# A change to a kernel

A Trainium2 kernel in raw Bass. Each change is traced through the code before it is run; then its result is given, and at the end why.

## The inputs

The reference program's inputs, by name, type and shape:

~~~text
x: float32 [6250, 160]
src: int32 [200000]
dst: int32 [200000]
edge_attr_10: float32 [200000, 10]
edge_attr_4: float32 [200000, 4]
edge_attr_64: float32 [200000, 64]
node_vec1: float32 [6250, 1]
node_vec1_n2: float32 [6250, 1]
node_vec1_n3: float32 [6250, 1]
L0_gnn_Ws_sc_a: float32 [64, 64]
L0_gnn_Wv_sc_a: float32 [32, 32]
L0_gnn_Ws_sc_c: float32 [64, 64]
L0_gnn_Wv_sc_c: float32 [32, 32]
L0_gnn_Ws_l1_a: float32 [64, 64]
L0_gnn_Wv_l1_a: float32 [32, 32]
L0_gnn_Ws_l1_c: float32 [64, 64]
L0_gnn_Wv_l1_c: float32 [32, 32]
L0_gnn_W_fc1: float32 [10, 100]
L0_gnn_W_fc2: float32 [100, 192]
L0_gnn_Ws_l2_a: float32 [96, 96]
L0_gnn_Wv_l2_a: float32 [96, 96]
L0_gnn_Ws_l2_c: float32 [96, 96]
L0_gnn_Wv_l2_c: float32 [96, 96]
L0_gnn_Ws_l3: float32 [96, 64]
L0_gnn_Wv_l3: float32 [96, 32]
L1_gnn_lin1_ws: float32 [64, 64]
L1_gnn_lin1_wv: float32 [32, 32]
L1_gnn_fc_w1: float32 [64, 64]
L1_gnn_fc_w2: float32 [64, 224]
L1_gnn_sc_ws: float32 [64, 96]
L1_gnn_sc_wv: float32 [32, 32]
L1_gnn_lin2_ws: float32 [96, 96]
L1_gnn_lin2_wv: float32 [128, 32]
~~~

## The kernel

This version passes the check below. Parts that the changes do not touch are left out, as marked.

~~~python
from contextlib import ExitStack
import numpy as np
import concourse.bass as bass
from concourse import mybir
F32 = mybir.dt.float32
I32 = mybir.dt.int32
ALU = mybir.AluOpType
ACT = mybir.ActivationFunctionType
P = 128
NODES, EDGES = 6250, 200000
S, V = 64, 32
V3 = 3 * V
D = V3 + S
NB0, H0 = 10, 100
NB1, H1 = 64, 64
# ... lines 16 to 19 left out
NT = TPU * UPB * NBODY
NPAD = NT * P
assert NPAD > NODES and (TPU * UPB) % 2 == 0
TPG = 4
GE = TPG * P
GPB = 4
BODIES = -(-EDGES // (GE * GPB))
G = BODIES * GPB
EPAD = G * GE
T = G * TPG
# ... lines 30 to 32 left out
GQ = 4
GP = G // GQ
# ... lines 35 to 37 left out
assert NPAD // WIN - 1 < 1 << EXTRA_BITS
WPITCH = 256
WARM_UP = 5
HALF = NT // 2
# ... lines 42 to 51 stand in the diff
R3, R2 = 1 / float(np.sqrt(3)), 1 / float(np.sqrt(2))
class Layer:
    def __init__(self, index):
        self.index = index
        self.wn = 192 if index == 0 else 256
        self.used = 320 if index == 0 else 512
        self.act_scales = 3 if index == 0 else 4
        self.tiles_per_product = 1 if index == 0 else 2
        self.kin = NB0 if index == 0 else 2 * NB1
        self.hid = H0 if index == 0 else 2 * H1
        self.group_cols = GE // self.tiles_per_product
        self.silu_scale = 1.0 if index == 0 else 1 / float(np.sqrt(NB1))
def kept_tensors(nc, ctx):
    w = {}
    for name, shape, dt in (
        ("fc1_0", [P, H0], F32), ("fc2_0", [H0, 192], F32), ("fc1_1", [P, P], F32), ("fc2_1", [P, 256], F32),
        ("node_s0", [P, 384], F32), ("node_v0", [P, 384], F32), ("node_s1", [P, 160], F32), ("node_v1", [P, 192], F32),
        ("out0", [P, 256], F32), ("out1", [P, 384], F32), ("ident", [P, P], F32), ("iota", [P, WIN], F32),
        ("attr", [P, NT, 3], F32), ("masked", [P, NT, 2], F32), ("table", [1, G, TAB], I32),
# ... lines 71 to 76 stand in the diff
    return row.rearrange("p (h n) -> p h n", n=GAP)[:, :, 0:MEAN]
def halves(row):
    return row.rearrange("p (h n) -> p h n", n=MEAN)
def at_least(engine, sem, value):
    if not (isinstance(value, int) and value <= 0):
        engine.wait_ge(sem, value)
def setup_phase(nc, d, w, sums):
    with ExitStack() as ctx:
        def sb(name, shape, dt=F32):
            return ctx.enter_context(nc.sbuf_tensor(name, shape, dt))
        def sem(name):
            return ctx.enter_context(nc.semaphore(name))
        CHUNKS = (0, 2, 6, 14, 22, 30, 40, NT)
        STORES = (0, 10, 20, 30, 40, 46, NT)
# ... lines 91 to 95 left out
        dst_by_group = sb("dst_by_group", [GP, GQ, GE], I32)
        lo_f, hi_f, span_f, extra_f, part_sum = (sb(n, [GP, GQ]) for n in ("lo_f", "hi_f", "span_f", "extra_f", "part_sum"))
        total = sb("total", [GP, 1])
        span_i, lo_i = sb("span_i", [GP, GQ], I32), sb("lo_i", [GP, GQ], I32)
# ... lines 100 to 104 left out
        dst_tile = sb("dst_tile_i", [P, T], I32)
        iota_i = sb("iota_i", [P, WIN], I32)
        h0 = sb("h0", [P, RING, D])
        ps_out = ctx.enter_context(nc.psum_tensor("ps_out", [P, 512], F32))
# ... lines 109 to 111 left out
        node_in, attr_in, weights_in, l_in = (sem(n) for n in ("node_in", "attr_in", "weights_in", "l_in"))
        x_in = [sem(f"s_x_in{c}") for c in range(len(CHUNKS) - 1)]
        dst_in, dtile_in, index_in = sem("dst_in"), sem("dtile_in"), sem("s_index_in")
        padded = sem("padded")
# ... lines 116 to 122 stand in the diff
        centre_mm, centred = sem("centre_mm"), sem("centred")
        rel_made, made = sem("rel_made"), sem("made")
        block = ctx.enter_context(nc.Block())
        SCALES = (
# ... lines 127 to 138 left out
        def _(sp):
            def load(c):
                a, b = CHUNKS[c] * P, CHUNKS[c + 1] * P
                sp.dma_start(x_v[0:V3, a:b], d["xT_v"][:, a:b]).then_inc(x_in[c], 16)
            def store(c):
                a, b = STORES[c], STORES[c + 1]
                sp.wait_ge(h_ready, b)
                at = a % RING
                for odd in range(2):
                    first, last = tile_of(a + odd), tile_of(b - 2 + odd) + 1
                    sp.dma_start(d["table0"][first * P:last * P, :].rearrange("(k p) n -> p k n", p=P),
                                 h0[:, at + odd:at + b - a:2, :]).then_inc(h_out if c else first_out, 16)
            load(0)
            sp.dma_start(w["node_v0"][:, :], d["node_v0"]).then_inc(node_in, 16)
            for c in range(1, len(CHUNKS) - 1):
                load(c)
# ... lines 155 to 174 stand in the diff
                    sp.dma_start(w["table"][:, :, :], d["tab_dram"].rearrange("(a g) c -> a g c", a=1)).then_inc(tab_in, 16)
            sp.wait_ge(first_out, 32)
            sp.wait_ge(h_out, 32 * (len(STORES) - 2))
            sp.wait_ge(tab_in, 16)
            sp.wait_ge(index_in, 16 * INDEX_BUFFERS)
        @block.gpsimd
        def _(pool):
# ... lines 182 to 188 left out
            nc.gpsimd.affine_select(out=earlier[:, :], in_=earlier[:, :], compare_op=ALU.is_ge, fill=0.0,
                                    base=-1, pattern=[[1, GP]], channel_multiplier=-1).then_inc(earlier_made, 1)
# ... lines 191 to 197 left out
        def _(act):
            def load(c):
                a, b = CHUNKS[c] * P // 2, CHUNKS[c + 1] * P // 2
                act.dma_start(x_s[:, a:b], d["xT_s"][:, a:b]).then_inc(x_in[c], 16)
            act.dma_start(w["node_s0"][:, :], d["node_s0"]).then_inc(node_in, 16)
            load(0)
            act.dma_start(w["attr"][:, :, :], d["attr"]).then_inc(attr_in, 16)
# ... lines 205 to 211 left out
            act.wait_ge(attr_in, 16)
# ... lines 213 to 217 left out
                                     scale=w["attr"][:, tile_of(k), 0:1]).then_inc(part_ready, 1)
# ... lines 219 to 229 left out
            nc.scalar.activation(w["out0"][:, 0:P].rearrange("p (k n) -> p k n", k=2)[:, :, 0:V],
                                 ps_out[:, 0:2 * V].rearrange("p (k n) -> p k n", k=2), ACT.Copy, scale=C_X).then_inc(scaled, 1)
            nc.scalar.activation(w["out0"][:, P:2 * P], ps_out[:, 2 * V:192], ACT.Copy, scale=C_X).then_inc(scaled, 1)
# ... lines 233 to 235 left out
            act.wait_ge(scaled, len(SCALES) + len(CENTRED_SCALES) + 2)
        @block.tensor
        def _(pe):
# ... lines 239 to 242 left out
            def project(k):
                if k in CHUNKS:
                    pe.wait_ge(padded, CHUNKS.index(k) + 1)
                    pe.wait_ge(x_in[CHUNKS.index(k)], 32)
# ... lines 247 to 251 left out
            def count_extras():
                pe.wait_ge(earlier_made, 1)
                pe.wait_ge(totalled, 1)
                nc.tensor.matmul(ps_before[0:GP, 0:1], earlier[:, :], total[:, :], start=True, stop=True).then_inc(counted, 1)
# ... lines 256 to 260 left out
            def fold_out0():
                pe.wait_ge(l_in, 32)
                for k in range(2):
                    nc.tensor.matmul(ps_out[:, V * k:V * k + V], l2[:, k, :], l3[:, S:S + V], start=True, stop=True)
                for k in range(2):
                    c0 = 2 * V + S * k
                    last = nc.tensor.matmul(ps_out[:, c0:c0 + S], l2[:, 2 + k, :], l3[:, 0:S], start=True, stop=True)
# ... lines 268 to 276 stand in the diff
        @block.vector
        def _(dve):
            def add_c(k):
                dve.wait_ge(part_ready, k + 1)
                nc.vector.scalar_tensor_tensor(
                    out=h0[:, k % RING, :], in0=ps_node[k % BANKS][:, D:2 * D], scalar=w["attr"][:, tile_of(k), 1:2],
                    in1=h0[:, k % RING, :], op0=ALU.mult, op1=ALU.add).then_inc(h_ready, 1)
# ... lines 284 to 325 stand in the diff
            def add_centre():
                dve.wait_ge(centre_mm, 1)
                nc.vector.tensor_tensor(w["node_v1"][:, :], w["node_v1"][:, :], ps_centre[:, 0:192], ALU.add).then_inc(centred, 1)
                nc.vector.tensor_tensor(w["node_s1"][:, :], w["node_s1"][:, :], ps_centre[:, 192:352], ALU.add).then_inc(centred, 1)
            def relative():
                dve.wait_ge(lo_in, 16)
                dve.wait_ge(dtile_in, 16)
                nc.vector.scalar_tensor_tensor(
                    out=w["dst_rel"][:, 0:T].rearrange("p (g t) -> p g t", t=TPG),
                    in0=dst_tile[:, :].rearrange("p (g t) -> p g t", t=TPG), scalar=float(NPAD - 1),
                    in1=lo_all[:, :].unsqueeze(2).broadcast_to([P, G, TPG]), op0=ALU.min, op1=ALU.subtract).then_inc(rel_made, 1)
            for c in range(len(CHUNKS) - 1):
                nc.vector.memset(x_v[V3:P, CHUNKS[c] * P:CHUNKS[c + 1] * P], 0.0).then_inc(padded, 1)
            dve.wait_ge(attr_in, 16)
            for k in range(NT):
# ... lines 341 to 369 stand in the diff
    table_dram = d[f"table{L}"]
    BASE_LOADS = 32 if L == 0 else 16
    with ExitStack() as ctx:
        def sb(name, shape, dt=F32):
            return ctx.enter_context(nc.sbuf_tensor(f"e{L}_{name}", shape, dt))
        def psum(name, shape):
            return ctx.enter_context(nc.psum_tensor(f"e{L}_{name}", shape, F32))
# ... lines 377 to 383 stand in the diff
        hidden = [sb(f"hidden{b}", [layer.hid, layer.group_cols]) for b in range(2)]
        match = [sb(f"match{j}", [P, TPG, 5, WIN]) for j in range(GPB)]
        match_x, msg_x = sb("match_x", [P, 5, WIN]), sb("msg_x", [P, layer.used])
        e_kept = [sb(f"e_kept{q}", [P, 2 * TPG, 6]) for q in range(2)]
# ... lines 388 to 391 left out
        ps_base = sum_banks[1][:, 4 * WIN:512]
        xb = sb("xb", [P, 2 * P])
        self_t = sb("self_t", [P, V3 + S1]) if L else None
# ... lines 395 to 401 stand in the diff
        gathered = [sem(f"gathered{j}") for j in range(GPB)]
        msg_done = [sem(f"msg_done{j}") for j in range(GPB)]
        hid_done, silu_done, w_done = sem("hid_done"), sem("silu_done"), sem("w_done")
        e_copied, scaled = sem("e_copied"), sem("scaled")
        matched = sem("matched")
        sum_done, added = sem("sum_done"), sem("added")
        x_rel, x_tile, x_matched, x_sum_done, x_added = (sem(n) for n in ("x_rel", "x_tile", "x_matched", "x_sum_done", "x_added"))
# ... lines 409 to 430 stand in the diff
                rows_of = bass.ds(i * P, P)
                if L == 0:
                    sp.dma_start(nodes[:, bass.ds(i, 1), :], d["x"][rows_of, :].rearrange("(k p) n -> p k n", p=P)).then_inc(base_in, 16)
                    sp.dma_start(xb[:, :], d["xT"][rows_of, :]).then_inc(base_in, 16)
                else:
                    sp.dma_start(xb[:, :], d["yT"][rows_of, :]).then_inc(base_in, 16)
# ... lines 437 to 488 stand in the diff
                g, q, e0 = GPB * i + j, j // 2, (j % 2) * TPG
                act.wait_ge(hid_done, g + 1)
# ... lines 491 to 496 stand in the diff
                for t in range(TPG):
# ... lines 498 to 509 stand in the diff
                if j % 2 == 0:
                    pe.wait_ge(inputs_in[j // 2], 16 * i + 16)
                at_least(pe, silu_done, GPB * i + j)
                n = layer.group_cols
                nc.tensor.matmul(ps_h[0:layer.hid, 0:n], w[f"fc1_{L}"][:, :], inputs[j // 2][:, (j % 2) * n:(j % 2) * n + n],
                                 start=True, stop=True).then_inc(hid_done, 1)
            def edge_weights(i, o):
                j = o % GPB
                pe.wait_ge(silu_done, GPB * i + o + 1)
                used, body = (o - 2) % GPB, i + (o - 2) // GPB
                if not (isinstance(body, int) and body < 0):
                    pe.wait_ge(msg_done[used], 16 * body + 16)
                fc2, n = w[f"fc2_{L}"], layer.wn
                for u in range(TPG // layer.tiles_per_product):
                    for h in range(layer.tiles_per_product):
                        c0, k = (u + 2 * h) * WPITCH, fc2.shape[0] // layer.tiles_per_product
                        last = nc.tensor.matmul(ps_w[j % 2][:, c0:c0 + n], hidden[j % 2][k * h:k * h + k, u * P:(u + 1) * P],
                                                fc2[k * h:k * h + k, :], start=True, stop=True)
                last.then_inc(w_done, 1)
# ... lines 529 to 563 left out
            def sum_group(i, o, with_base=False):
                g, j = GPB * i + o, o % GPB
                extras = pe.value_load(w["table"][0:1, bass.ds(g, 1), 1:2], min_val=0, max_val=NPAD // WIN - 1)
                pe.wait_ge(msg_done[j], 16 * (i + o // GPB) + 16)
                pe.wait_ge(scaled, g + 1)
                for t in range(TPG):
                    last = tile_sums(ps_sum[j % 2], msg[j % 2][:, t, :], match[j][:, t, :, :], t == 0, t == TPG - 1)
                if with_base:
                    last = base(i)
                last.then_inc(sum_done, 1)
                with pe.If(extras):
                    before = pe.value_load(w["table"][0:1, bass.ds(g, 1), 2:3], min_val=0, max_val=G * (NPAD // WIN))
                    with pe.Fori(0, extras) as x:
                        with pe.Fori(0, TPG) as t:
                            pe.wait_ge(x_matched, TPG * (before + x) + t + 1)
                            tile_sums(ps_sum[j % 2], msg_x, match_x, True, True).then_inc(x_sum_done, 1)
            if L == 0:
                pe.wait_ge(zeroed, 4)
            for j in range(GPB):
                hid(0, j)
                if j >= 1:
# ... lines 585 to 592 stand in the diff
                    hid(i, j)
                    edge_weights(i, j - 1)
                    sum_group(i, j - 2, j == 3)
            with pe.Fori(NT, BODIES) as i:
# ... lines 597 to 604 left out
        def _(dve):
            if L == 0:
                for q in range(2):
                    nc.vector.memset(inputs[q][:, :], 0.0).then_inc(zeroed, 1)
            if L == 0:
                for b in range(2):
                    nc.vector.memset(ps_sum[b], 0.0).then_inc(zeroed, 1)
            nc.vector.tensor_copy(iota, w["iota"][:, :]).then_inc(prepared, 1)
            dve.wait_ge(prepared, 1)
# ... lines 614 to 619 left out
            def window_of(g):
                both = dve.value_load(w["table"][0:1, bass.ds(g, 1), 0:1], min_val=0, max_val=(NPAD << EXTRA_BITS) - 1)
                return (nc.s_assert_within(both >> EXTRA_BITS, 0, NPAD - 1,
                                           skip_runtime_bounds_check_because="setup keeps destinations below NPAD"),
                        nc.s_assert_within(both & ((1 << EXTRA_BITS) - 1), 0, NPAD // WIN - 1,
                                           skip_runtime_bounds_check_because="a span is below NPAD"))
            def node_terms(i):
                row = nodes[:, bass.ds(i, 1), :].rearrange("p k n -> p (k n)")
                if L == 0:
                    nc.vector.scalar_tensor_tensor(out=features(row), in0=halves(ps_base[:, 0:D]), scalar=w["attr"][:, bass.ds(i, 1), 0],
                                                   in1=features(row), op0=ALU.mult, op1=ALU.add).then_inc(base_part, 1)
                    dve.wait_ge(base_part, i + 1)
                    nc.vector.scalar_tensor_tensor(out=features(row), in0=halves(ps_base[:, D:2 * D]), scalar=w["attr"][:, bass.ds(i, 1), 1],
                                                   in1=features(row), op0=ALU.mult, op1=ALU.add)
# ... lines 634 to 638 left out
            def add_group(i, o, window_at, earlier, count, with_base=False):
# ... lines 640 to 648 left out
                with dve.If(extras):
                    before = dve.value_load(w["table"][0:1, bass.ds(g, 1), 2:3], min_val=0, max_val=G * (NPAD // WIN))
                    with dve.Fori(0, extras) as x:
                        dve.wait_ge(added, g + 1)
                        nc.vector.tensor_scalar(rel_of(g), rel_of(g), -float(WIN), None, ALU.add).then_inc(x_rel, 1)
                        there = nc.s_assert_within(
                            start + (x + 1) * WIN, 0, NPAD - 1,
                            skip_runtime_bounds_check_because="extras count the whole windows up to a destination below NPAD")
                        at = sums[:, :, bass.ds(there, WIN)]
                        e0 = (j % 2) * TPG
                        with dve.Fori(0, TPG) as t:
                            done = TPG * (before + x) + t + 1
# ... lines 661 to 665 left out
                            dve.wait_ge(x_tile, done)
                            for c, e in enumerate((1, 2, 3, 0)):
                                last = nc.vector.tensor_tensor(
                                    match_x[:, c:c + 1, :], match_x[:, 4:5, :],
                                    e_kept[j // 2][:, bass.ds(t + e0, 1), e:e + 1].broadcast_to([P, 1, WIN]), ALU.mult)
                            last.then_inc(x_matched, 1)
                            dve.wait_ge(x_sum_done, done)
                            nc.vector.tensor_tensor(at, at, window, ALU.add).then_inc(x_added, 1)
                            dve.wait_ge(x_added, done)
# ... lines 675 to 677 left out
            def messages(i, j):
                g, q, e0 = GPB * i + j, j // 2, (j % 2) * TPG
                if j % 2 == 0:
                    dve.wait_ge(attr_in[q], 16 * i + 16)
                    if not (isinstance(i, int) and g == 0):
                        dve.wait_ge(msg_done[(j - 1) % GPB], 16 * (i + (j - 1) // GPB) + 16)
                    if L == 0:
                        nc.vector.tensor_copy(e_p, attr[q][:, :, :])
                    nc.vector.tensor_copy(e_kept[q][:, :, :], attr[q][:, :, :]).then_inc(e_copied, 1)
                match_group(g + AHEAD, match[(j + AHEAD) % GPB]).then_inc(matched, 1)
                if j % 2 == 0:
                    dve.wait_ge(e_copied, 2 * i + q + 1)
                r, m = rows[j], msg[j % 2]
                def comps(ap):
                    return ap.rearrange("p t (c n) -> p t c n", n=V)
                if layer.act_scales == 3:
# ... lines 694 to 700 stand in the diff
                    return wt[:, :, w0:w0 + V].unsqueeze(2).broadcast_to([P, TPG, 3, V])
                nc.vector.tensor_tensor(m[:, :, 0:128].rearrange("p t (k n) -> p t k n", k=2),
                                        wt[:, :, 0:128].rearrange("p t (k n) -> p t k n", k=2),
                                        r[:, :, 0:S].unsqueeze(2).broadcast_to([P, TPG, 2, S]), ALU.mult)
                nc.vector.tensor_tensor(comps(m[:, :, 128:224]), w_v(128), comps(r[:, :, 64:160]), ALU.mult)
                window_at = None if isinstance(g, int) and g == 0 else window_of(g - 1)
                last = nc.vector.tensor_tensor(comps(m[:, :, 224:320]), w_v(160), comps(r[:, :, 64:160]), ALU.mult)
                if L == 1:
                    nc.vector.tensor_tensor(comps(m[:, :, 320:416]), w_v(192), comps(r[:, :, 64:160]), ALU.mult)
# ... lines 710 to 715 stand in the diff
                window_at = messages(0, j)
                if j >= 1:
                    add_group(0, j - 1, window_at, matched, j + 1 + AHEAD, j == 2)
            with dve.Fori(1, NT) as i:
# ... lines 720 to 727 left out
            dve.wait_ge(added, G)
def layer0_nodes_phase(nc, d, w, sums, nodes):
    with ExitStack() as ctx:
        def sb(name, shape):
            return ctx.enter_context(nc.sbuf_tensor(f"m_{name}", shape, F32))
        def psum(name, shape):
            return ctx.enter_context(nc.psum_tensor(f"m_{name}", shape, F32))
        def sem(name):
            return ctx.enter_context(nc.semaphore(f"m_{name}"))
# ... lines 737 to 746 left out
        index_in = sem("index_in")
        yT_out = [sem(f"yT_out{u}") for u in range(RING_T // TPU)]
        h_out = [sem(f"h_out{u}") for u in range(RING_H // TPU)]
        agg_mm, y_part, y_done, statted, momented = (sem(n) for n in ("agg_mm", "y_part", "y_done", "statted", "momented"))
        eps_made, dev_done, rs_done, ars_done, tr_mm, tr_copied, next_mm, h_ready = (
            sem(n) for n in ("eps_made", "dev_done", "rs_done", "ars_done", "tr_mm", "tr_copied", "next_mm", "h_ready"))
        block = ctx.enter_context(nc.Block())
        @block.gpsimd
        def _(pool):
# ... lines 756 to 759 left out
        def _(sp):
            for k in range(INDEX_BUFFERS):
                sp.dma_start(w["index"][k][:, :], d["src"][:, STEP * k:STEP * (k + 1)]).then_inc(index_in, 16)
            def rows(name, a, b):
# ... lines 764 to 783 left out
        def _(act):
            def copy(n):
                act.wait_ge(tr_mm, n + 1)
                if n % TPU == 0 and n >= RING_T:
                    u = n // TPU
                    act.wait_ge(yT_out[u % len(yT_out)], 16 * (u // len(yT_out)))
                at_least(act, next_mm, n - RING_T + 1)
                nc.scalar.activation(yT[:, n % RING_T, :], ps_tr[n % 2][:, 0:2 * P], ACT.Copy).then_inc(tr_copied, 1)
# ... lines 792 to 812 left out
        def _(pe):
# ... lines 814 to 823 left out
            def transpose(n):
                pe.wait_ge(momented, n + 1)
                at_least(pe, tr_copied, n - 1)
                nc.tensor.transpose(ps_tr[n % 2][:, 0:P], nodes[:, n, 0:P], w["ident"][:, :])
                nc.tensor.transpose(ps_tr[n % 2][:, P:2 * P], nodes[:, n, ROW - 2 - P:ROW - 2], w["ident"][:, :]).then_inc(tr_mm, 1)
# ... lines 829 to 843 left out
        def _(dve):
# ... lines 845 to 882 left out
def layer1_nodes_phase(nc, d, w, sums, nodes):
    with ExitStack() as ctx:
        def sb(name, shape):
            return ctx.enter_context(nc.sbuf_tensor(f"f_{name}", shape, F32))
        def sem(name):
            return ctx.enter_context(nc.semaphore(f"f_{name}"))
# ... lines 889 to 893 left out
        STORES = (0, 5, 10, 15, 20, 25, 30, 35, 40, 45, 48, NT)
# ... lines 895 to 908 left out
        def _(sp):
            def rows(name, a, b):
# ... lines 911 to 920 left out
        def _(pe):
# ... lines 922 to 929 left out
        def _(act):
# ... lines 931 to 958 left out
        def _(dve):
# ... lines 960 to 964 left out
                nc.vector.scalar_tensor_tensor(out=pre[n % RING][:, :], in0=ps[n % BANKS][:, 0:O1], scalar=w["attr"][:, n, 0:1],
                                               in1=self_rows[:, n, :], op0=ALU.mult, op1=ALU.add).then_inc(pre_ready, 1)
            def gate(n):
                dve.wait_ge(acted, n + 1)
                nc.vector.scalar_tensor_tensor(
                    out=post[n % RING][:, 0:V3].rearrange("p (c n) -> p c n", n=V),
                    in0=tanh[n % RING][:, :].unsqueeze(1).broadcast_to([P, 3, V]), scalar=1.0,
                    in1=pre[n % RING][:, 0:V3].rearrange("p (c n) -> p c n", n=V), op0=ALU.add, op1=ALU.mult).then_inc(gated, 1)
# ... lines 973 to 986 left out
            def shifts(b):
                of = slice(BATCHES[b], BATCHES[b + 1])
                dve.wait_ge(rs_done, b + 1)
                nc.vector.scalar_tensor_tensor(out=shift[:, of], in0=moments_of[:, of, 0], scalar=-1.0, in1=rs[:, of],
                                               op0=ALU.mult, op1=ALU.mult).then_inc(shift_done, 1)
            nc.vector.memset(eps[:, :], EPS).then_inc(eps_made, 1)
            for turn in range(NT + SHIFTS + 1):
# ... lines 994 to 1003 left out
                if turn - RECIPROCALS in BATCHES[1:]:
                    reciprocals(BATCHES.index(turn - RECIPROCALS) - 1)
                if turn - SHIFTS in BATCHES[1:]:
                    shifts(BATCHES.index(turn - SHIFTS) - 1)
# ... lines 1008 to 1015 stand in the diff
)
SCRATCH = (
    ("table0", (NPAD, D), F32), ("table1", (NPAD, D), F32), ("yT", (NPAD, 2 * P), F32), ("self1", (NPAD, V3 + S1), F32),
    ("lo_dram", (G,), I32), ("tab_dram", (G, TAB), I32),
# ... lines 1020 to 1034 left out
def lay_out(inputs):
    a = {k: np.asarray(v) for k, v in inputs.items()}
    f = np.float32
    def padded(v, n, fill=0):
        out = np.full((n,) + v.shape[1:], fill, v.dtype)
        out[:v.shape[0]] = v
        return out
    def by_partition(v):
        return np.ascontiguousarray(np.swapaxes(v.reshape((-1, P) + v.shape[1:]), 0, 1))
# ... lines 1044 to 1055 left out
    r["xT_v"] = in_turn(xv.T)
    r["xT_s"] = np.concatenate([x[:NPAD // 2, :S].T, x[NPAD // 2:, :S].T], 0)
    xT = np.zeros((NT, P, 2, P), f)
    xT[:, 0:V3, 0] = xv.reshape(NT, P, V3).transpose(0, 2, 1)
# ... lines 1060 to 1073 stand in the diff
    r["fc1_1"] = np.zeros((P, P), f)
    r["fc1_1"][:H1, :H1] = r["fc1_1"][H1:, H1:] = L1["fc_w1"]
    fc2 = np.concatenate([L1["fc_w2"], L1["fc_w2"][:, 192:224]], 1)
    r["fc2_1"] = np.concatenate([fc2, fc2], 0)
# ... lines 1078 to 1096 left out
    for k, attr in enumerate("ac"):
# ... lines 1098 to 1111 left out
~~~

## The check

Each version is built for the chip and then run in the instruction-level simulator with its race detector on. The run must end, and the outputs must be finite and agree with the reference within bounds. A version can fail by a data race, a semaphore race, a deadlock, NaN or inf, wrong values, a read of memory that it has not written, or a refusal by the build. The simulator fills memory that was never written with NaN and refuses most reads of bytes that still belong to an earlier tile.

## Change 1, to the kernel above

~~~diff
--- before.py
+++ after.py
@@ -42,10 +42,23 @@
 GAP, ROW = 82, 164
 MEAN, VAR = 80, 81
 AHEAD = 2
-STEP = 2 * TPG
-INDEX_BUFFERS = 4
-assert BODIES % 2 == 0 and NT % 2 == 0 and INDEX_BUFFERS == 4
+HALF_BODY = 2 * TPG
+STEP = GPB * TPG
+INDEX_BUFFERS = 2
+EMPTY = (2, 1, 1, 1)
+assert 0 <= EPAD - EDGES - sum(EMPTY) * P <= (TPG - EMPTY[0]) * P
+assert BODIES % 2 == 0 and NT % 2 == 0 and INDEX_BUFFERS == 2
 GATHERED = 16 * TPG
+FIRST, SPAN = 2, 8
+SPANS = (BODIES - FIRST) // SPAN
+BATCH = 8
+PER_BODY = 4
+FETCHED, FETCHED_GROUP = (3, 7), 1
+PER_TILE = P // BATCH
+assert FIRST + SPAN * SPANS == BODIES and (NT - FIRST) % SPAN == 0 and SPAN == 2 * FETCHED[0] + 2
+assert PER_BODY * SPAN == 2 * PER_TILE
+def fetched_tile(span, which):
+    return ((FIRST + span * SPAN + FETCHED[which]) * GPB + FETCHED_GROUP) * TPG + TPG - 1
 C_S, C_X = float(np.sin(np.pi / 8)), float(np.cos(np.pi / 8))
 INV_NN = 0.25
 EPS = 1e-5
@@ -71,6 +84,7 @@
         ("dst_rel", [P, T + AHEAD * TPG], F32), ("rs", [P, NT], F32), ("ars", [P, NT], F32),
     ):
         w[name] = ctx.enter_context(nc.sbuf_tensor("k_" + name, shape, dt))
+    w["row_index"] = [ctx.enter_context(nc.sbuf_tensor(f"k_row_index{a}", [PER_TILE, BATCH], I32)) for a in range(2)]
     w["index"] = [ctx.enter_context(nc.sbuf_tensor(f"k_index{k}", [P, STEP], I32)) for k in range(INDEX_BUFFERS)]
     return w
 def features(row):
@@ -116,7 +130,7 @@
         identity, iota_made, earlier_made, zero_made, minus_made = (
             sem(n) for n in ("identity", "iota_made", "earlier_made", "zero_made", "minus_made"))
         out0_done, out0_cleared, scaled = (sem(n) for n in ("out0_done", "out0_cleared", "scaled"))
-        low, grp, totalled, counted = (sem(n) for n in ("low", "grp", "totalled", "counted"))
+        low, high, grp, totalled, counted = (sem(n) for n in ("low", "high", "grp", "totalled", "counted"))
         lo_out, lo_in, tab_out, tab_in = (sem(n) for n in ("lo_out", "lo_in", "tab_out", "tab_in"))
         node_mm, part_ready, h_ready = (sem(n) for n in ("s_node_mm", "s_part_ready", "s_h_ready"))
         first_out, h_out = sem("s_first_out"), sem("s_h_out")
@@ -155,20 +169,21 @@
             sp.dma_start(dst_by_group[:, :, :], d["dst_by_group"]).then_inc(dst_in, 16)
             for name in OTHERS:
                 sp.dma_start(w[name][:, :], d[name]).then_inc(weights_in, 16)
+            store(0)
             sp.dma_start(dst_tile[:, :], d["dst_tile"]).then_inc(dtile_in, 16)
             sp.dma_start(l2[:, :, :], d["l2"]).then_inc(l_in, 16)
             sp.dma_start(l3[:, :], d["l3"]).then_inc(l_in, 16)
             for k in range(INDEX_BUFFERS):
                 sp.dma_start(w["index"][k][:, :], d["src"][:, STEP * k:STEP * (k + 1)]).then_inc(index_in, 16)
-            for c in range(len(STORES) - 1):
+            for c in range(1, len(STORES) - 1):
                 store(c)
                 if STORES[c + 1] == 30:
-                    sp.wait_ge(low, 2)
+                    sp.wait_ge(low, GQ + 1)
                     sp.dma_start(d["lo_dram"].rearrange("(p q) -> p q", q=GQ), lo_i[:, :]).then_inc(lo_out, 16)
-                if STORES[c + 1] == 40:
                     sp.wait_ge(lo_out, 16)
                     sp.dma_start(lo_all[:, :], d["lo_dram"].rearrange("(a g) -> a g", a=1).broadcast_to([P, G])).then_inc(lo_in, 16)
-                    sp.wait_ge(grp, 12)
+                if STORES[c + 1] == 40:
+                    sp.wait_ge(grp, 11)
                     sp.dma_start(d["tab_dram"].rearrange("(p q) c -> p q c", q=GQ), entries[:, :, :]).then_inc(tab_out, 16)
                 if STORES[c + 1] == 46:
                     sp.wait_ge(tab_out, 16)
@@ -268,9 +283,9 @@
                 last.then_inc(out0_done, 1)
             for k in range(NT):
                 project(k)
-                if k == 35:
+                if k == 39:
                     count_extras()
-                if k == 41:
+                if k == 42:
                     centre()
                 if k == 44:
                     fold_out0()
@@ -284,42 +299,43 @@
             def small():
                 nc.vector.memset(w["out0"][:, :], 0.0).then_inc(out0_cleared, 1)
                 nc.vector.memset(w["dst_rel"][:, T:T + AHEAD * TPG], 0.0)
-            def lowest():
+            def lowest(q):
                 dve.wait_ge(dst_in, 16)
-                nc.vector.tensor_reduce(lo_f[:, :], dst_by_group[:, :, :], mybir.AxisListType.X, ALU.min).then_inc(low, 1)
+                nc.vector.tensor_reduce(lo_f[:, q:q + 1], dst_by_group[:, q, :], mybir.AxisListType.X, ALU.min).then_inc(low, 1)
+            def highest(q):
+                nc.vector.tensor_reduce(hi_f[:, q:q + 1], dst_by_group[:, q, :], mybir.AxisListType.X, ALU.max).then_inc(high, 1)
             def lowest_kept():
-                dve.wait_ge(low, 1)
+                dve.wait_ge(low, GQ)
                 nc.vector.tensor_scalar(lo_i[:, :], lo_f[:, :], float(NPAD - 1), None, ALU.min).then_inc(low, 1)
-            def highest():
-                nc.vector.tensor_reduce(hi_f[:, :], dst_by_group[:, :, :], mybir.AxisListType.X, ALU.max).then_inc(grp, 1)
             def spans():
-                dve.wait_ge(grp, 1)
+                dve.wait_ge(low, GQ)
+                dve.wait_ge(high, GQ)
                 nc.vector.scalar_tensor_tensor(out=span_f[:, :], in0=hi_f[:, :], scalar=float(NPAD - 1), in1=lo_f[:, :],
                                                op0=ALU.min, op1=ALU.subtract).then_inc(grp, 1)
-                dve.wait_ge(grp, 2)
+                dve.wait_ge(grp, 1)
                 nc.vector.tensor_scalar(span_i[:, :], span_f[:, :], 0.0, None, ALU.max).then_inc(grp, 1)
             def extras():
+                dve.wait_ge(grp, 2)
+                nc.vector.tensor_scalar(span_i[:, :], span_i[:, :], 3, None, ALU.arith_shift_right).then_inc(grp, 1)
                 dve.wait_ge(grp, 3)
-                nc.vector.tensor_scalar(span_i[:, :], span_i[:, :], 3, None, ALU.arith_shift_right).then_inc(grp, 1)
+                nc.vector.tensor_scalar(span_i[:, :], span_i[:, :], 205, None, ALU.mult).then_inc(grp, 1)
                 dve.wait_ge(grp, 4)
-                nc.vector.tensor_scalar(span_i[:, :], span_i[:, :], 205, None, ALU.mult).then_inc(grp, 1)
-                dve.wait_ge(grp, 5)
                 nc.vector.tensor_scalar(entries[:, :, 1], span_i[:, :], 10, None, ALU.arith_shift_right).then_inc(grp, 1)
             def totals():
-                dve.wait_ge(grp, 6)
+                dve.wait_ge(grp, 5)
                 nc.vector.tensor_copy(extra_f[:, :], entries[:, :, 1]).then_inc(grp, 1)
-                dve.wait_ge(low, 2)
+                dve.wait_ge(low, GQ + 1)
                 nc.vector.scalar_tensor_tensor(out=entries[:, :, 0], in0=lo_i[:, :], scalar=float(1 << EXTRA_BITS),
                                                in1=entries[:, :, 1], op0=ALU.mult, op1=ALU.add)
-                dve.wait_ge(grp, 7)
+                dve.wait_ge(grp, 6)
                 nc.vector.tensor_reduce(total[:, :], extra_f[:, :], mybir.AxisListType.X, ALU.add).then_inc(totalled, 1)
                 nc.vector.memset(part_sum[:, 0:1], 0.0).then_inc(grp, 1)
                 nc.vector.memset(entries[:, :, 3], 0)
             def partial(q):
-                dve.wait_ge(grp, 8 + q)
+                dve.wait_ge(grp, 7 + q)
                 nc.vector.tensor_tensor(part_sum[:, q + 1:q + 2], part_sum[:, q:q + 1], extra_f[:, q:q + 1], ALU.add).then_inc(grp, 1)
             def table_entries():
-                dve.wait_ge(grp, 11)
+                dve.wait_ge(grp, 10)
                 dve.wait_ge(counted, 1)
                 nc.vector.tensor_tensor(entries[:, :, 2], part_sum[:, :], ps_before[0:GP, 0:1].broadcast_to([GP, GQ]),
                                         ALU.add).then_inc(grp, 1)
@@ -341,29 +357,30 @@
                 add_c(k)
                 if k == 8:
                     small()
-                if k == 13:
-                    lowest()
-                if k == 17:
-                    highest()
-                if k == 25:
+                if k in (24, 25, 26, 27):
+                    lowest(k - 24)
+                if k in (28, 29, 30, 31):
+                    highest(k - 28)
+                if k == 29:
                     lowest_kept()
-                if k == 27:
+                if k == 32:
                     spans()
-                if k == 29:
+                if k == 33:
                     extras()
-                if k == 31:
+                if k == 34:
                     totals()
-                if k in (33, 34, 35):
-                    partial(k - 33)
-                if k == 38:
+                if k in (35, 36, 37):
+                    partial(k - 35)
+                if k == 39:
                     table_entries()
-                if k == 45:
+                if k == 41:
+                    relative()
+                if k == 44:
                     add_centre()
             for c in range(2):
                 nc.vector.tensor_tensor(w["masked"][:, :, c], w["attr"][:, :, c], w["attr"][:, :, 2], ALU.mult)
             dve.wait_ge(iota_made, 1)
             nc.vector.tensor_copy(w["iota"][:, :], iota_i[:, :]).then_inc(rel_made, 1)
-            relative()
             dve.wait_ge(rel_made, 2)
 def edge_phase(nc, d, w, sums, nodes, layer):
     L = layer.index
@@ -377,7 +394,7 @@
         def sem(name):
             return ctx.enter_context(nc.semaphore(f"e{L}_{name}"))
         index, dst_rel = w["index"], w["dst_rel"]
-        attr = [sb(f"attr{q}", [P, 2 * TPG, 6]) for q in range(2)]
+        attr = [sb(f"attr{q}", [P, HALF_BODY, 6]) for q in range(2)]
         inputs = [sb(f"inputs{q}", [P, 2 * layer.group_cols]) for q in range(2)]
         rows = [sb(f"rows{j}", [P, TPG, D]) for j in range(GPB)]
         msg = [sb(f"msg{b}", [P, TPG, layer.used]) for b in range(2)]
@@ -395,7 +412,11 @@
         ps_misc = psum("misc", [P, 512])
         iota = ps_misc[:, 0:WIN]
         e_p = ps_misc[:, 64:112].rearrange("p (t c) -> p t c", c=6)
-        prepared, zeroed = sem("prepared"), sem("zeroed")
+        kept_rows = [sb(f"kept_rows{a}", [P, D]) for a in range(2)]
+        row_index = w["row_index"]
+        prepared, zeroed, cleared = sem("prepared"), sem("zeroed"), sem("cleared")
+        row_index_in, row_in = ([sem(f"{name}{a}") for a in range(2)] for name in ("row_index_in", "row_in"))
+        placed = sem("placed")
         index_in = [sem(f"index_in{k}") for k in range(INDEX_BUFFERS)]
         attr_in = [sem(f"attr_in{q}") for q in range(2)]
         inputs_in = [sem(f"inputs_in{q}") for q in range(2)]
@@ -409,22 +430,22 @@
         base_in, base_part, self_ready, self_out = (
             sem(n) for n in ("base_in", "base_part", "self_ready", "self_out"))
         block = ctx.enter_context(nc.Block())
+        def input_cols(i, q):
+            cols = 2 * layer.group_cols
+            return d[f"inputs{L}"][:, bass.ds((2 * i + q) * cols, cols)]
+        def attr_cols(i, q):
+            return d["edge_attr"][:, bass.ds((2 * i + q) * HALF_BODY, HALF_BODY), :]
         @block.sync
         def _(sp):
-            def load(i, q, k):
-                later = not (isinstance(i, int) and i == 0)
-                if later:
-                    for j in (2 * q, 2 * q + 1):
-                        sp.wait_ge(gathered[j], GATHERED * i)
-                    sp.dma_start(index[k][:, :], d["src"][:, bass.ds((2 * i + q + 2) * STEP, STEP)]).then_inc(index_in[k], 32)
-                    sp.wait_ge(hid_done, GPB * i - GPB + 2 * q + 2)
-                cols = 2 * layer.group_cols
-                if L == 0 and not later:
-                    sp.wait_ge(zeroed, 2)
-                sp.dma_start(inputs[q][0:layer.kin, :], d[f"inputs{L}"][:, bass.ds((2 * i + q) * cols, cols)]).then_inc(inputs_in[q], 16)
-                if later:
-                    sp.wait_ge(sum_done, GPB * i - GPB + 2 * q + 2)
-                sp.dma_start(attr[q][:, :, :], d["edge_attr"][:, bass.ds((2 * i + q) * STEP, STEP), :]).then_inc(attr_in[q], 16)
+            def load_index(i, parity):
+                landed = [GATHERED * i - 16 * EMPTY[j] for j in range(GPB)]
+                if not isinstance(i, int):
+                    for value in landed:
+                        sp.compute_val(value)
+                    sp.wait_ge(prepared, 1)
+                for j in range(GPB):
+                    sp.wait_ge(gathered[j], landed[j])
+                sp.dma_start(index[1 - parity][:, :], d["src"][:, bass.ds((i + 1) * STEP, STEP)]).then_inc(index_in[1 - parity], 32)
             def load_base(i):
                 if not (isinstance(i, int) and i == 0):
                     sp.wait_ge(sum_done, GPB * i - GPB + 2)
@@ -437,52 +458,110 @@
             def store_self(i):
                 sp.wait_ge(self_ready, i + 1)
                 sp.dma_start(d["self1"][bass.ds(i * P, P), :], self_t[:, :]).then_inc(self_out, 16)
-            def body(i, parity, with_base):
-                for q in range(2):
-                    load(i, q, (2 * parity + q + 2) % INDEX_BUFFERS)
+            def load_row_index(which, span):
+                sp.dma_start(row_index[which][:, :], d["row_index"][:, which, bass.ds(span * BATCH, BATCH)]).then_inc(row_index_in[which], 16)
+            def fetch_rows(which, batch):
+                _, numbers = nc.values_load_multi_w_load_instructions(
+                    row_index[which][batch:batch + 1, :], engines=[sp.engine], min_val=0, max_val=NPAD - 1,
+                    skip_runtime_bounds_check_because="sources are node numbers")
+                for r in range(BATCH):
+                    p = batch * BATCH + r
+                    sp.dma_start(kept_rows[which][p:p + 1, :], table_dram[bass.ds(numbers[r], 1), :]).then_inc(row_in[which], 16)
+            def await_row_index(which, span):
+                landed = 16 * (span + 1)
+                if not isinstance(span, int):
+                    sp.compute_val(landed)
+                    sp.wait_ge(prepared, 1)
+                sp.wait_ge(row_index_in[which], landed)
+            def place_rows(span, which):
+                landed, summed = 16 * P * (span + 1), GPB * (FIRST + SPAN * span + FETCHED[which] - 1) + FETCHED_GROUP + 1
+                sp.compute_val(landed)
+                sp.compute_val(summed)
+                sp.wait_ge(prepared, 1)
+                sp.wait_ge(row_in[which], landed)
+                sp.wait_ge(sum_done, summed)
+                sp.dma_start(rows[FETCHED_GROUP][:, TPG - 1, :], kept_rows[which][:, :]).then_inc(placed, 16)
+            def fetching_body(span, position, with_base):
+                i = FIRST + SPAN * span + position
+                which, turn = ((position + 1) // PER_BODY) % 2, (position + 1) % PER_BODY
+                fetched_for = span + 1 if position == SPAN - 1 else span
+                if position not in FETCHED:
+                    sp.sem_inc(placed, 16)
+                load_index(i, position % 2)
+                if turn == 0:
+                    await_row_index(which, fetched_for)
+                fetch_rows(which, PER_BODY * turn)
+                if position in FETCHED:
+                    place_rows(span, FETCHED.index(position))
                 if with_base:
                     load_base(i)
-                if with_base and L == 1 and not (isinstance(i, int) and i == 0):
+                if with_base and L == 1:
                     store_self(i - 1)
-            for parity in range(2):
-                body(parity, parity, True)
-            with sp.Fori(1, NT // 2) as pair:
-                for parity in range(2):
-                    body(2 * pair + parity, parity, True)
+                for k in range(1, PER_BODY):
+                    fetch_rows(which, PER_BODY * turn + k)
+                if turn == PER_BODY - 1:
+                    load_row_index(which, fetched_for + 1)
+            def spans(first, last, with_base):
+                with sp.Fori(first, last) as span:
+                    for position in range(SPAN):
+                        fetching_body(span, position, with_base)
+            if L == 0:
+                sp.wait_ge(zeroed, 2)
+            for q in range(2):
+                sp.dma_start(inputs[q][0:layer.kin, :], input_cols(0, q)).then_inc(inputs_in[q], 16)
+                sp.dma_start(attr[q][:, :, :], attr_cols(0, q)).then_inc(attr_in[q], 16)
+            load_base(0)
+            for which in range(2):
+                load_row_index(which, 0)
+            sp.sem_inc(placed, 16)
+            sp.sem_inc(placed, 16)
+            load_index(1, 1)
+            load_base(1)
+            if L == 1:
+                store_self(0)
+            await_row_index(0, 0)
+            for k in range(PER_BODY):
+                fetch_rows(0, k)
+            spans(0, SPANS // 2, True)
             if L == 1:
                 store_self(NT - 1)
-            with sp.Fori(NT // 2, BODIES // 2) as pair:
-                for parity in range(2):
-                    body(2 * pair + parity, parity, False)
+            spans(SPANS // 2, SPANS, False)
+            for which in range(2):
+                sp.wait_ge(row_index_in[which], 16 * (SPANS + 1))
+            sp.wait_ge(row_in[0], 16 * (P * SPANS + PER_BODY * BATCH))
             for k in range(2):
                 sp.wait_ge(index_in[k], 16 * BODIES)
             if L == 1:
                 sp.wait_ge(self_out, 16 * NT)
         @block.gpsimd
         def _(pool):
-            def gather(count, used, parity, j):
-                k = 2 * parity + j // 2
-                if not isinstance(count, int):
+            def gather(i, position, j):
+                k = position % 2
+                started = not isinstance(i, int)
+                if started:
+                    count, summed = 16 * (i - position % 2), GPB * i + j - GPB + 1
+                    pool.compute_val(count)
+                    pool.compute_val(summed)
                     pool.wait_ge(prepared, 1)
                     pool.wait_ge(index_in[k], count)
-                    pool.wait_ge(msg_done[j], used)
-                elif parity:
-                    pool.wait_ge(msg_done[j], 16)
-                for t in range(TPG):
-                    c = (j % 2) * TPG + t
+                    pool.wait_ge(sum_done, summed)
+                elif i:
+                    pool.wait_ge(sum_done, GPB * i + j - GPB + 1)
+                fetched = started and position in FETCHED and j == FETCHED_GROUP
+                tiles = range(0 if started or i else EMPTY[j], TPG - 1 if fetched else TPG)
+                for t in tiles:
+                    c = j * TPG + t
                     pool.indirect_dma_start(
                         out=rows[j][:, t, :], out_offset=None, in_=table_dram,
                         in_offset=bass.IndirectOffsetOnAxis(ap=index[k][:, c:c + 1], axis=0),
-                    ).then_inc(gathered[j], 16)
-            for parity in range(2):
+                    ).then_inc(gathered[j], 32 if fetched and t == tiles[-1] else 16)
+            for i in range(FIRST):
                 for j in range(GPB):
-                    gather(0, 0, parity, j)
-            with pool.Fori(32, 16 * BODIES, 32) as count:
-                odd = count + 16
-                pool.compute_val(odd)
-                for parity in range(2):
+                    gather(i, i, j)
+            with pool.Fori(0, SPANS) as span:
+                for position in range(SPAN):
                     for j in range(GPB):
-                        gather(count, odd if parity else count, parity, j)
+                        gather(FIRST + SPAN * span + position, position, j)
         @block.scalar
         def _(act):
             def scale_matches(i, j):
@@ -491,6 +570,8 @@
                 at_least(act, w_done, g - 1)
                 nc.scalar.activation(hidden[j % 2][:, :], ps_h[0:layer.hid, 0:layer.group_cols], ACT.Silu,
                                      scale=layer.silu_scale).then_inc(silu_done, 1)
+                if j % 2 == 1:
+                    act.dma_start(inputs[q][0:layer.kin, :], input_cols(i + 1, q)).then_inc(inputs_in[q], 16)
                 if j % 2 == 0:
                     act.wait_ge(attr_in[q], 16 * i + 16)
                 act.wait_ge(matched, g + 1)
@@ -498,12 +579,20 @@
                     for c, e in enumerate((1, 2, 3, 0)[:layer.act_scales]):
                         last = nc.scalar.activation(match[j][:, t, c, :], match[j][:, t, 4, :], ACT.Copy,
                                                     scale=attr[q][:, e0 + t, e:e + 1])
+                    if t == 0 and j % 2 == 0 and not (isinstance(g, int) and g == 0):
+                        done = GPB * i + j
+                        act.wait_ge(scaled, done)
+                        act.wait_ge(e_copied, 2 * i + q)
+                        act.dma_start(attr[1 - q][:, :, :], attr_cols(i + q, 1 - q)).then_inc(attr_in[1 - q], 16)
                 last.then_inc(scaled, 1)
             for j in range(GPB):
                 scale_matches(0, j)
             with act.Fori(1, BODIES) as i:
                 for j in range(GPB):
                     scale_matches(i, j)
+            for q in range(2):
+                act.wait_ge(inputs_in[q], 16 * (BODIES + 1))
+                act.wait_ge(attr_in[q], 16 * (BODIES + 1 - q))
         @block.tensor
         def _(pe):
             def hid(i, j):
@@ -585,8 +674,9 @@
                     edge_weights(0, j - 1)
                 if j >= 2:
                     sum_group(0, j - 2, j == 3)
-            pe.wait_ge(silu_done, GPB)
-            for c in range(WARM_UP):
+            if L == 0:
+                pe.wait_ge(silu_done, GPB)
+            for c in range(WARM_UP if L == 0 else 0):
                 nc.tensor.matmul(ps_h[:, 0:256], w["ident"][:, :], w["fc2_1"][:, :], start=True, stop=True)
             with pe.Fori(1, NT) as i:
                 for j in range(GPB):
@@ -694,7 +784,11 @@
                     dve.wait_ge(matched, g + 1)
                     nc.vector.tensor_tensor(match[j][:, :, 3, :], e_p[:, e0:e0 + TPG, 0:1].broadcast_to([P, TPG, WIN]),
                                             match[j][:, :, 4, :], ALU.mult)
-                dve.wait_ge(gathered[j], GATHERED * i + GATHERED)
+                dve.wait_ge(gathered[j], GATHERED * i + GATHERED - 16 * EMPTY[j])
+                if isinstance(i, int):
+                    dve.wait_ge(cleared, GPB)
+                if j == FETCHED_GROUP:
+                    dve.wait_ge(placed, 16 * i + 16)
                 dve.wait_ge(w_done, g + 1)
                 wt = ps_w[j % 2][:, :].rearrange("p (t n) -> p t n", n=WPITCH)
                 def w_v(w0):
@@ -710,6 +804,8 @@
                     last = nc.vector.tensor_tensor(comps(m[:, :, 416:512]), w_v(224), comps(r[:, :, 64:160]), ALU.mult)
                 last.then_inc(msg_done[j], 16)
                 return window_at
+            for j in range(GPB):
+                nc.vector.memset(rows[j][:, 0:EMPTY[j], :], 0.0).then_inc(cleared, 1)
             for g in range(AHEAD):
                 match_group(g, match[g]).then_inc(matched, 1)
             for j in range(GPB):
@@ -1008,8 +1104,10 @@
 INPUTS = (
     ("x", (NPAD, ROW), F32), ("xT_v", (V3, NPAD), F32), ("xT_s", (P, NPAD // 2), F32), ("xT", (NPAD, 2 * P), F32),
     ("attr", (P, NT, 3), F32),
-    ("src", (P, T + 2 * STEP), I32), ("dst_tile", (P, T), I32), ("dst_by_group", (GP, GQ, GE), I32),
-    ("edge_attr", (P, T, 6), F32), ("inputs0", (NB0, EPAD), F32), ("inputs1", (2 * NB1, EPAD // 2), F32),
+    ("src", (P, T + 2 * STEP), I32), ("dst_tile", (P, T), I32),
+    ("row_index", (PER_TILE, 2, (SPANS + 2) * BATCH), I32), ("dst_by_group", (GP, GQ, GE), I32),
+    ("edge_attr", (P, T + STEP, 6), F32), ("inputs0", (NB0, EPAD + STEP * P), F32),
+    ("inputs1", (2 * NB1, (EPAD + STEP * P) // 2), F32),
     ("fc1_0", (P, H0), F32), ("fc2_0", (H0, 192), F32), ("fc1_1", (P, P), F32), ("fc2_1", (P, 256), F32),
     ("node_s0", (P, 384), F32), ("node_v0", (P, 384), F32), ("node_s1", (P, 160), F32), ("node_v1", (P, 192), F32),
     ("out1", (P, 384), F32), ("l2", (MID, 4, P), F32), ("l3", (MID, S + V), F32),
@@ -1060,14 +1158,30 @@
     xT[:, 0:S, 1] = x[:, :S].reshape(NT, P, S).transpose(0, 2, 1)
     r["xT"] = xT.reshape(NPAD, 2 * P)
     r["attr"] = by_partition(padded(np.concatenate([a["node_vec1"], a["node_vec1_n2"], a["node_vec1_n3"]], 1), NPAD))
-    r["src"] = by_partition(padded(a["src"], EPAD + 2 * STEP * P))
-    dst = padded(a["dst"], EPAD, NODES)
+    slot = np.full(EPAD, -1)
+    free = np.ones(EPAD, bool)
+    for g in range(GPB):
+        free[g * GE:g * GE + EMPTY[g] * P] = False
+    free[EMPTY[0] * P:EPAD - EDGES - sum(EMPTY[1:]) * P] = False
+    slot[free] = np.arange(EDGES)
+    following = np.minimum.accumulate(np.where(slot < 0, EDGES, slot)[::-1])[::-1]
+    def in_slots(v):
+        return np.where((slot >= 0).reshape((-1,) + (1,) * (v.ndim - 1)), v[following], 0).astype(v.dtype)
+    r["src"] = by_partition(padded(in_slots(a["src"]), EPAD + 2 * STEP * P))
+    by_tile = padded(in_slots(a["src"]), EPAD).reshape(T, PER_TILE, BATCH)
+    r["row_index"] = np.zeros((PER_TILE, 2, SPANS + 2, BATCH), np.int32)
+    for span in range(SPANS):
+        for which in range(2):
+            r["row_index"][:, which, span] = by_tile[fetched_tile(span, which)]
+    r["row_index"] = r["row_index"].reshape(PER_TILE, 2, -1)
+    dst = a["dst"][following]
     r["dst_tile"] = by_partition(dst)
     r["dst_by_group"] = dst.reshape(GP, GQ, GE)
-    e = padded(a["edge_attr_4"], EPAD)
-    r["edge_attr"] = by_partition(np.concatenate([e, e[:, 1:3]], 1))
-    r["inputs0"] = padded(a["edge_attr_10"], EPAD).T.copy()
-    r["inputs1"] = padded(a["edge_attr_64"], EPAD).reshape(G, 2, 2, P, NB1).transpose(1, 4, 0, 2, 3).reshape(2 * NB1, EPAD // 2)
+    e = in_slots(a["edge_attr_4"])
+    r["edge_attr"] = by_partition(padded(np.concatenate([e, e[:, 1:3]], 1), EPAD + STEP * P))
+    r["inputs0"] = padded(in_slots(a["edge_attr_10"]), EPAD + STEP * P).T.copy()
+    inputs1 = padded(in_slots(a["edge_attr_64"]), EPAD + STEP * P)
+    r["inputs1"] = inputs1.reshape(-1, 2, 2, P, NB1).transpose(1, 4, 0, 2, 3).reshape(2 * NB1, -1)
     L0 = {k[7:]: v for k, v in a.items() if k.startswith("L0_gnn_")}
     L1 = {k[7:]: v for k, v in a.items() if k.startswith("L1_gnn_")}
     r["fc1_0"], r["fc2_0"] = padded(L0["W_fc1"], P), L0["W_fc2"]
~~~

### Trace

1. Hunks in order.
 - Constants: `STEP` 8 to 16 columns, two index buffers, `EMPTY`, the span constants.
 - Kept tensors: two `row_index` [16, 8] I32.
 - Setup semaphores: `high` added.
 - Setup SP: `store(0)` earlier, `low`/`grp` thresholds, `lo_all` load moved.
 - Setup PE: turns of `count_extras` and `centre`.
 - Setup DVE: reductions split by q, `grp` renumbered, `relative` at k=41.
 - Edge allocations: `kept_rows`, and semaphores `cleared`, `row_index_in`, `row_in`, `placed`.
 - Edge SP: index loads, row fetches, `place_rows`.
 - Pool: gathers guarded by `sum_done`, one tile skipped in fetched bodies.
 - ACT: now issues the `inputs` and `attr` loads.
 - PE: warm-up only for L=0.
 - DVE: waits on `cleared` and `placed`, four memsets.
 - Host: slots, `row_index`, padded arrays.

2. Constants. BODIES = 98, G = 392, EPAD = 200704. Padding is 704 slots; 5*128 = 640 leaves 64, and 0 <= 64 <= 256. SPANS = 96/8 = 12. `(NT - FIRST) % SPAN == 0` fits NT = 50, and `spans(0, SPANS // 2, True)` then covers bodies 2 to 49. PER_TILE = 16 and 4*8 = 2*16. The asserts hold.

3. Setup counts. `low` reaches 4 by `lowest` and 5 by `lowest_kept`; SP waits `GQ + 1`. `high` reaches 4. `grp` goes: spans 1, 2; extras 3, 4, 5; totals 6, 7; partials 8, 9, 10; table 11. The waits are 1; 2, 3, 4; 5, 6; 7, 8, 9; 10; and 11 on SP. All agree. `rel_made` gets one from `relative` and one from iota, and the wait is 2.

4. Can setup deadlock? `store(0)` needs `h_ready` 10; DVE at k<10 only adds `small`, so it does not need the loads behind the store. `relative` at k=41 needs `dtile_in` and `lo_in`; SP issues the latter after `h_ready` 30 and `low` 5 (k=29). `table_entries` at k=39 needs `counted`, queued on PE right after `project(39)` and needing `totalled` from k=34. No cycle there. The body of `centre` is left out.

5. Index loads. `load_index(1, 1)` writes index[0] with columns 32 to 47 once `gathered[j]` is 64 - 16*EMPTY[j], which is 32, 48, 48, 48; body 0 gathers 2, 3, 3, 3 tiles. Body 2 on Pool waits 16*2 = 32, body 3 waits 16*(3-1) = 32 on index[1], body 4 waits 64. Last: i = 97 waits 16*96 = 1536, and 48 loads of 32 give 1536. The SP tail waits 16*98 = 1568 on each buffer: load_index i = 1, 3, ..., 97 is 49 loads into index[0]; i = 2, 4, ..., 96 is 48 into index[1].

6. That last line needs checking: `fetching_body` runs i = 2 to 97, so even i = 2..96 is 48 loads of index[1-0] = index[1], and odd i = 1, 3, ..., 97 is 49 of index[0]. Position parity equals i parity. 7. The SP tail is `for k in range(2): sp.wait_ge(index_in[k], 16 * BODIES)`. Is it met for k = 1? The only increments are in `load_index`, `.then_inc(index_in[1 - parity], 32)`. For index_in[1] that is i = 2, 4, ..., 96: 48 * 32 = 1536. The wait is for 1568. The last odd body, 97, was loaded at i = 96. No `load_index(0, 0)` is called; in layer 0 body 1's indices come from setup, whose `sem("s_index_in")` is another semaphore, and the edge phase makes its own `e{L}_index_in1`.

8. Does the old code explain the constant? There k was `(2 * parity + q + 2) % INDEX_BUFFERS` with four buffers. Odd i filled k = 0 and 1, so i = 1, 3, ..., 97 gave each 49 * 32 = 1568. Even i filled k = 2 and 3, 48 loads each, not waited on in the tail. With two buffers the 1568 still fits index_in[0], while index_in[1] takes the role of old 2 and 3 and stops at 1536. SP therefore never passes this wait, on any schedule.

9. Row fetches. Body 1 fetches batches 0 to 3 for which = 0; positions 0, 1, 2 fetch 4 to 15; position 3 places. Which = 1 is fetched in positions 3 to 6 and placed in 7. `row_index_in[0]` gets spans 0 to 12, 13*16 = 208 = 16*(SPANS+1). `row_in[0]` ends at 16*(128*12 + 32), as its tail waits. The host has SPANS + 2 = 14 spans, so span 12 is inside.

10. `placed`. DVE waits 16*i + 16 at j = 1. Before body 5 the count is 80. `place_rows` issues its DMA with 16, and SP then opens body 6 with `sp.sem_inc(placed, 16)`, with no wait on the placement. Could that increment meet the wait for 96 before the DMA lands? Between them stand `load_base(5)`, which waits `sum_done` 18, the same value `place_rows` waited for, `store_self` for L = 1, and fetches issued without a wait. Nothing orders the completion first; issuing later DMAs does not, as the Trainium skill's DMA page says. This is a possible semaphore race, with a read of rows[1] tile 3 behind it. On an ordinary timing the 24 fetches issued in between give the placement time to land.

11. Pool guards. Gather (i, j) waits `sum_done` 4i + j - 3, the sum of body i-1 group j, which follows its `msg_done` and so its full `gathered` count. Counts of two bodies do not mix. Fetched bodies issue three gathers with 16 + 16 + 32 = 64.

12. ACT loads. inputs[q] is refilled after `hid_done` g+1 with j odd, so both halves are read. attr[1] for body i is loaded at j = 0 after `scaled` 4i and `e_copied` 2i; attr[0] for body i+1 at j = 2 after 4i+2 and 2i+1. Tail: inputs 1 + 98 = 99 each; attr[0] 99 and attr[1] 98. All met. The enlarged `edge_attr` and `inputs` hold body 98.

13. Memsets: `cleared` reaches 4 and body 0 waits for it; the cleared tiles are exactly those the gathers skip. Body 1 overwrites them only after `sum_done`.

14. Weighing. The `placed` race depends on timing or on how the detector judges mixed increments. The shortfall on `index_in[1]` is arithmetic, 1536 against 1568, and holds in the very first edge phase. SP cannot leave its block, so the phase never ends. The forecast is a hang, with the semaphore race on `placed` as the rival should it be reported in body 5 before the tail.

Verdict before the run: it deadlocks (chance of passing: 4 in 100).

### Result

The version failed with a semaphore race.

~~~text
SemaphoreRace: SP (I-1984) increments semaphore 148:e0_placed from 96 to 112 and is not ordered after DVE (I-8107)'s wait for it >= 96, which can be met by SP (I-1789) (incremented it to 96) and also by this update: on hardware the wait may pass after either.
~~~

## Trying a fix

Step 10 found it: SP I-1789 is body 5's placement, raising e0_placed to 96; I-1984 is body 6's `sp.sem_inc(placed, 16)`, raising it to 112; DVE I-8107 waits for 96. SP must await the placement first. Steps 5 to 8 found the unreachable `index_in[1]` tail, mended too.

~~~diff
--- before.py
+++ after.py
@@ -486,4 +486,6 @@
                 which, turn = ((position + 1) // PER_BODY) % 2, (position + 1) % PER_BODY
                 fetched_for = span + 1 if position == SPAN - 1 else span
+                if (position - 1) % SPAN in FETCHED:
+                    sp.wait_ge(placed, 16 * i)
                 if position not in FETCHED:
                     sp.sem_inc(placed, 16)
@@ -531,5 +533,5 @@
             sp.wait_ge(row_in[0], 16 * (P * SPANS + PER_BODY * BATCH))
             for k in range(2):
-                sp.wait_ge(index_in[k], 16 * BODIES)
+                sp.wait_ge(index_in[k], 32 * (BODIES // 2 - k))
             if L == 1:
                 sp.wait_ge(self_out, 16 * NT)
~~~

At positions 4 and 0 SP waits for 16*i, so each increment after a placement follows the increments that DVE's wait counts. The first position 0 needs 32, already given. The wait also orders refilling `kept_rows` after its placement read. Tail waits become 1568 and 1536, matching 49 and 48 loads. The placement is already issued, so no cycle arises. Remaining risks are SP registers and a race so far hidden; success is likelier. Chance of passing: 76 in 100.

The patched version passed the check.

The run confirms the two edits together under the check; neither was run alone, and the patched version was not run on a chip. The wait on `placed` cures the race and gives up some overlap: SP holds the loads and row fetches after a fetched body until the placement lands. "SP must await the placement first" is too strong: ordering the increment after DVE's wait, through a later `sum_done`, would also be safe.

## Why change 1 failed

For a wait for at least a count, a later increment is safe when it is ordered after the wait, or after the increments that the wait counted. The plain increment was ordered after neither. By the Trainium skill's DMA page, issue order is not completion order, and only the full 16 of a DMA shows that its data landed.

Before the change there was no `placed`: each tile of `rows` came from a Pool gather that counted on `gathered[j]`, and the next gather into it waited for `msg_done[j]`.

A chip could be harmed too: DVE may read `rows[1]` tile 3 before the new rows arrive. How often that happens is not run.

The tail is a separate fault: a closing wait may ask for no more than the increments its semaphore gets, and two buffers used in turn need not get the same number.

The trace in hindsight. Step 14 went wrong. Step 10 had the reported race, but step 14 called it something that "depends on timing" and put the shortfall on `index_in[1]` first because that holds on every schedule. It named the race only as a rival, "should it be reported in body 5 before the tail", and did not work out which is met first. The pair stands at bodies 5 and 6 of layer 0, while `sp.wait_ge(index_in[k], 16 * BODIES)` is reached only after body 97. The race detector needs a missing order, not an unlucky run, so step 10's remark that 24 fetches give the placement time to land could not defer the report.

The second fault recounts correctly in steps 7 and 8. The patched version does not have it, since its wait becomes `32 * (BODIES // 2 - k)`. That the failing version would also hang there follows from the count, but no run showed it.

To carry over. Where more than one source raises a semaphore, such as DMA completions and plain increments by the issuing queue, check that each increment that a wait does not count is ordered after that wait, or after the increments that the wait counts. When a run has both an early unordered pair and a certain hang in its tail, the race detector reaches the pair first.
